# A change to a kernel

A Trainium2 kernel in raw Bass. Each change is traced through the code before it is run; then its result is given, and at the end why.

## The inputs

From the reference program:

~~~python
kernel_name = 'mk_adj_preln_d2_adj_r2_13f6dd'
~~~

The reference program's inputs, by name, type and shape:

~~~text
x: float32 [2048, 512]
adj: float32 [2048, 2048]
L0_gnn_adj_scaling_factor: float32 []
L0_gnn_weight: float32 [512, 512]
L0_gnn_wgt_alpha: float32 []
L0_gnn_act_alpha: float32 []
L0_gnn_act_alpha2: float32 []
~~~

## The kernel

This version passes the check below.

~~~python
import numpy as np
import concourse.bass as bass
from concourse import mybir
from contextlib import ExitStack
P = 128
N = 2048
D = 512
T = N // P
KD = D // P
W = N // 2
B = W // P
UNITS = 2 * T
PAIR = 2 * N
ACT_LEVELS = 2 ** 4 - 1
WGT_LEVELS = 2 ** 3 - 1
SA = 256.0
SG = 256.0
SZ = 32.0
GROUPS = (0, 4, 10, T)
MAGIC = 1.5 * 2.0 ** 23
EPS = 1e-5
SPILL = 7
def gnn_kernel(nc, x, adj, adj_scale, weight, wgt_alpha, act_alpha, act_alpha2, out):
    f32, f16 = mybir.dt.float32, mybir.dt.float16
    ALU, ACT = mybir.AluOpType, mybir.ActivationFunctionType
    ds = bass.ds
    ctx = ExitStack()
    with ctx:
        def sb(name, cols, dt=f32):
            return ctx.enter_context(nc.sbuf_tensor(name, [P, cols], dt))
        def pb(name, cols, dt=f32):
            return ctx.enter_context(nc.psum_tensor(name, [P, cols], dt))
        def sem(name):
            return ctx.enter_context(nc.semaphore(name))
        z_dram = nc.dram_tensor("z_spill", [T - SPILL, P, 2 * D], f16, kind="Internal").ap()
        at = sb("at", T * PAIR, f16)
        feat = sb("feat", T * D)
        featp = feat[:, :].bitcast(f16)
        small = sb("small", T * D, f16)
        a_in = sb("a_in", 4 * W)
        split = sb("split", 2 * 2 * W, f16)
        tmp = sb("tmp", 2 * D)
        tmpp = tmp[:, :].bitcast(f16)
        ident = sb("ident", P, f16)
        mean_of = sb("mean_of", P)
        scal = sb("scal", 4)
        rec = sb("rec", 4)
        cst = sb("cst", 8)
        c_act, c_sup, c_out, c_wgt = cst[:, 0:1], cst[:, 1:2], cst[:, 2:3], cst[:, 3:4]
        pos_magic, neg_magic = cst[:, 4:5], cst[:, 5:6]
        st = sb("st", 4 * 6)
        mv = sb("mv", T * 2)
        mv3 = mv[:, :].rearrange("p (t two) -> p t two", two=2)
        agg = sb("agg", 2)
        pause = sb("pause", 1)
        mean = sb("mean", T)
        var = sb("var", 2 * T)
        inv = sb("inv", 2 * T)
        nt1 = sb("nt1", 2 * T)
        nt2 = sb("nt2", 2 * T)
        rowsum = sb("rowsum", UNITS)
        mask = sb("mask", T)
        rd = sb("rd", T)
        cz = sb("cz", T)
        wstat = sb("wstat", 4)
        neg_mean = wstat[:, 2:3]
        def late(tile, off, cols, dt):
            v = at[:, tile * PAIR + off:tile * PAIR + off + cols * (2 if dt == f32 else 1)]
            return v.bitcast(f32) if dt == f32 else v
        acc = late(15, 0, N, f32)
        w_raw = late(14, 0, KD * D, f32)
        w_int = late(13, 0, KD * D, f16)
        hq = [late(13, 2048 + 1024 * k, 2 * D, f16) for k in range(2)]
        xq = [late(12, 2048 * k, 2 * D, f32) for k in range(2)]
        sq = [late(11, 2048 * k, 2 * D, f32) for k in range(2)]
        hT = [late(10, 1024 * k, 2 * D, f16) for k in range(2)]
        ps_t = [pb(f"ps_t{k}", W, f16) for k in range(2)]
        ps_u = pb("ps_u", 2 * D)
        ps_uh = ps_u[:, :].bitcast(f16)
        ps_p = pb("ps_p", 2 * D)
        ps_m = pb("ps_m", D)
        def t_bank(q, part):
            return ps_t[part][:, :] if q % 2 == 0 else ps_uh[:, part * W:(part + 1) * W]
        def sup_banks(m):
            return ps_u if m % 2 == 0 else ps_p
        scal_in = sem("scal_in")
        w_in = sem("w_in")
        x_in = [sem(f"x_in{n}") for n in range(T // 2)]
        a_arr = [sem(f"a_arr{k}") for k in range(4)]
        x1_stored = sem("x1_stored")
        z_stored = [sem("z_stored0"), sem("z_stored1")]
        z_back = [sem(f"z_back{k}") for k in range(T - SPILL)]
        x1_back = [sem("x1_back0"), sem("x1_back1")]
        out_stored = [sem("out_stored0"), sem("out_stored1")]
        consts = sem("consts")
        chain = sem("chain")
        cst_ready = sem("cst_ready")
        var_ready = sem("var_ready")
        sd_ready = sem("sd_ready")
        wst_ready = sem("wst_ready")
        neg_mean_ready = sem("neg_mean_ready")
        wst_ps = sem("wst_ps")
        w_ready = sem("w_ready")
        xq_ready = sem("xq_ready")
        hq_ready = sem("hq_ready")
        hT_ps = sem("hT_ps")
        hT_ready = sem("hT_ready")
        sup_ps = sem("sup_ps")
        sup_out = sem("sup_out")
        sup_clamped = sem("sup_clamped")
        sq_ready = sem("sq_ready")
        hi_ready = sem("hi_ready")
        lo_ready = sem("lo_ready")
        thi_ps = sem("thi_ps")
        tlo_ps = sem("tlo_ps")
        athi = sem("athi")
        atlo = sem("atlo")
        acc_done = sem("acc_done")
        col_ps = sem("col_ps")
        prod_done = sem("prod_done")
        prod_free = sem("prod_free")
        gt_ready = sem("gt_ready")
        ghi = sem("ghi")
        g_ready = sem("g_ready")
        sum_ready = sem("sum_ready")
        shi = sem("shi")
        slo = sem("slo")
        half_used = sem("half_used")
        zhi = sem("zhi")
        y_done = sem("y_done")
        block = ctx.enter_context(nc.Block())
        adj_cols = adj.rearrange("(j p) c -> p j c", p=P)
        x_tiles = x.rearrange("(t p) d -> p t d", p=P)
        out_tiles = out.rearrange("(t p) d -> p t d", p=P)
        feat3 = feat[:, :].rearrange("p (t d) -> p t d", d=D)
        def unit_in(k):
            return a_in[:, k * W:(k + 1) * W]
        def part(k, lo):
            return split[:, (2 * k + lo) * W:(2 * k + lo + 1) * W]
        def at_half(r, lo, h):
            return at[:, ds(r * PAIR + lo * N + h * W, W)]
        def at_block(r, lo, j):
            return at[:, ds(r * PAIR + lo * N + j * P, P)]
        def g_part(t, lo):
            return featp[:, ds(t * 2 * D + lo * D, D)]
        def z_part(j, lo):
            if j < SPILL:
                return small[:, (2 * j + lo) * D:(2 * j + lo + 1) * D]
            return g_part(j - SPILL, lo)
        @block.sync
        def _(sp):
            def load_x(n):
                sp.dma_start(feat3[:, 2 * n:2 * n + 2, :], x_tiles[:, 2 * n:2 * n + 2, :]).then_inc(x_in[n], 16)
            load_x(0)
            sp.dma_start(w_raw.rearrange("p (k d) -> p k d", d=D),
                         weight.rearrange("(k p) d -> p k d", p=P)).then_inc(w_in, 16)
            load_x(1)
            for n, v in enumerate((adj_scale, wgt_alpha, act_alpha, act_alpha2)):
                sp.dma_start(scal[:, n:n + 1], v.partition_broadcast(P)).then_inc(scal_in, 16)
            for n in range(2, T // 2):
                load_x(n)
            def rows(lot, k):
                sp.dma_start(unit_in(k), adj[ds((2 * lot + k // 2) * P, P), (k % 2) * W:(k % 2 + 1) * W])\
                  .then_inc(a_arr[k], 16)
            for k in range(4):
                rows(0, k)
            with sp.Fori(1, UNITS // 4) as lot:
                for k in range(4):
                    sp.wait_ge(hi_ready, 4 * lot + k - 3)
                    sp.wait_ge(lo_ready, 4 * lot + k - 3)
                    sp.wait_ge(acc_done, 4 * lot + k - 3)
                    rows(lot, k)
            def store_x1(n, t, k):
                sp.wait_ge(prod_free, 2 + t + k)
                if not (isinstance(n, int) and n == 0):
                    sp.wait_ge(x1_stored, 16 * n)
                sp.dma_start(out_tiles[:, ds(t, k), :], feat3[:, ds(t, k), :]).then_inc(x1_stored, 16)
            store_x1(0, 0, 4)
            store_x1(1, 4, 4)
            def columns(lot, k):
                sp.dma_start(unit_in(k).rearrange("p (j c) -> p j c", c=P),
                             adj_cols[:, (k % 2) * B:(k % 2 + 1) * B, ds((2 * lot + k // 2) * P, P)])\
                  .then_inc(a_arr[k], 16)
            for k in range(4):
                sp.wait_ge(hi_ready, UNITS - 3 + k)
                sp.wait_ge(lo_ready, UNITS - 3 + k)
                sp.wait_ge(acc_done, UNITS - 3 + k)
                columns(0, k)
            with sp.Fori(0, 4) as k:
                store_x1(k + 2, 2 * k + 8, 2)
            def spill(m, n):
                sp.wait_ge(prod_free, 18 + m + 1)
                sp.dma_start(z_dram[ds(m - SPILL, 1), :, :].rearrange("a p d -> p (a d)"),
                             tmpp[:, n * 2 * D:(n + 1) * 2 * D]).then_inc(z_stored[n], 16)
            def sum_lot(c, last, spills):
                for k in range(4):
                    if not last:
                        sp.wait_ge(slo, 4 * c + k + 1)
                        columns(c + 1, k)
                    if spills and k == 1:
                        spill(2 * c - 1, 1)
                if spills:
                    spill(2 * c, 0)
            with sp.Fori(0, 4) as c:
                sum_lot(c, False, False)
            with sp.Fori(4, 7) as c:
                sum_lot(c, False, True)
            sum_lot(7, True, True)
            spill(T - 1, 1)
            for k in range(T - SPILL):
                m = SPILL + k
                sp.wait_ge(half_used, UNITS - 1 if k < B else UNITS)
                sp.wait_ge(z_stored[m % 2], 16 * ((m - SPILL) // 2 + 1))
                sp.dma_start(featp[:, k * 2 * D:(k + 1) * 2 * D], z_dram[k]).then_inc(z_back[k], 16)
            def load_x1(t, n):
                sp.dma_start(a_in[:, n * D:(n + 1) * D], out[ds(t * P, P), :]).then_inc(x1_back[n], 16)
            def store_out(t, n):
                sp.wait_ge(prod_free, 34 + t + 1)
                sp.dma_start(out[ds(t * P, P), :], a_in[:, (2 + n) * D:(3 + n) * D]).then_inc(out_stored[n], 16)
            sp.wait_ge(slo, UNITS)
            sp.wait_ge(x1_stored, 16 * 6)
            for n in range(2):
                load_x1(n, n)
            with sp.Fori(0, T // 2 - 1) as c:
                for n in range(2):
                    store_out(2 * c + n, n)
                    load_x1(2 * c + n + 2, n)
            for n in range(2):
                store_out(T - 2 + n, n)
            for n in range(2):
                sp.wait_ge(out_stored[n], 16 * (T // 2))
        @block.gpsimd
        def _(pool):
            nc.gpsimd.memset(mean_of[:, :], 1.0 / P).then_inc(consts, 1)
            nc.gpsimd.memset(ident[:, :], 0.0).then_inc(consts, 1)
            pool.wait_ge(consts, 2)
            nc.gpsimd.affine_select(out=ident[:, :], in_=ident[:, :], compare_op=ALU.not_equal, fill=1.0,
                                    base=0, pattern=[[-1, P]], channel_multiplier=1).then_inc(consts, 1)
            def accumulate(lot, k, first):
                half = acc[:, (k % 2) * W:(k % 2 + 1) * W]
                pool.wait_ge(a_arr[k], 16 * (lot + 1))
                if first and k < 2:
                    nc.gpsimd.tensor_copy(half, unit_in(k)).then_inc(acc_done, 1)
                else:
                    pool.wait_ge(acc_done, 4 * lot + k - 1)
                    nc.gpsimd.tensor_tensor(half, half, unit_in(k), ALU.add).then_inc(acc_done, 1)
            for n in range(T // 2):
                pool.wait_ge(sup_out, n + 1)
                nc.gpsimd.tensor_scalar(sq[n % 2], sq[n % 2], MAGIC + ACT_LEVELS, MAGIC,
                                        ALU.min, ALU.max).then_inc(sup_clamped, 1)
                pool.wait_ge(sup_clamped, n + 1)
                nc.gpsimd.tensor_scalar(small[:, 2 * n * D:2 * (n + 1) * D], sq[n % 2], -MAGIC, 1.0,
                                        ALU.add, ALU.mult).then_inc(sq_ready, 1)
                if 2 <= n < 6:
                    accumulate(0, n - 2, True)
            with pool.Fori(1, UNITS // 4) as lot:
                for k in range(4):
                    accumulate(lot, k, False)
        @block.scalar
        def _(act):
            def root(n, a, b):
                act.wait_ge(var_ready, n)
                nc.scalar.activation(nt1[:, a:b] if isinstance(a, int) else nt1[:, ds(a, b)],
                                     var[:, a:b] if isinstance(a, int) else var[:, ds(a, b)],
                                     ACT.Sqrt).then_inc(sd_ready, 1)
            act.wait_ge(w_in, 16)
            nc.scalar.activation(w_int, w_raw, ACT.Copy, accum_out=wstat[:, 0:1]).then_inc(wst_ready, 1)
            act.wait_ge(wst_ps, 1)
            nc.scalar.activation(neg_mean, ps_m[:, 0:1], ACT.Copy, scale=-1.0 / (KD * D)).then_inc(neg_mean_ready, 1)
            act.wait_ge(neg_mean_ready, 1)
            nc.scalar.activation(w_int, w_raw, ACT.Square, bias=neg_mean,
                                 accum_out=wstat[:, 1:2]).then_inc(wst_ready, 1)
            root(1, GROUPS[0], GROUPS[1])
            root(2, T, T + 1)
            root(3, GROUPS[1], GROUPS[2])
            def hi_rows(u, q, lot):
                act.wait_ge(a_arr[q % 4], 16 * (lot + 1))
                if not (isinstance(u, int) and u < 2):
                    act.wait_ge(thi_ps, u - 1)
                    act.wait_ge(lo_ready, u - 1)
                nc.scalar.activation(part(q % 2, 0), unit_in(q % 4), ACT.Copy, scale=SA,
                                     accum_out=rowsum[:, ds(u, 1)]).then_inc(hi_ready, 1)
            def hi_columns(u, r, q):
                act.wait_ge(thi_ps, u + 1)
                nc.scalar.activation(at_half(r, 0, q % 2), t_bank(q, 0), ACT.Copy).then_inc(athi, 1)
            for n in range(T // 2 + 2):
                if n < T // 2:
                    if n == 3:
                        root(4, GROUPS[2], GROUPS[3])
                    act.wait_ge(xq_ready, n + 1)
                    if n >= 2:
                        act.wait_ge(hT_ps, n - 1)
                    nc.scalar.activation(hq[n % 2], xq[n % 2], ACT.Relu, bias=neg_magic).then_inc(hq_ready, 1)
                if 1 <= n <= T // 2:
                    m = n - 1
                    act.wait_ge(hT_ps, m + 1)
                    if m >= 2:
                        act.wait_ge(sup_ps, m - 1)
                    nc.scalar.activation(hT[m % 2], ps_t[m % 2][:, :], ACT.Copy).then_inc(hT_ready, 1)
                if n in (5, 6):
                    hi_rows(n - 5, n - 5, 0)
                if n >= 2:
                    m = n - 2
                    act.wait_ge(sup_ps, m + 1)
                    if m >= 2:
                        act.wait_ge(sq_ready, m - 1)
                    nc.scalar.activation(sq[m % 2], sup_banks(m)[:, :], ACT.Identity,
                                         bias=pos_magic, scale=c_sup).then_inc(sup_out, 1)
                if n == T // 2:
                    hi_columns(0, 0, 0)
            with act.Fori(0, (UNITS - 4) // 4) as b:
                for q in range(4):
                    u = 4 * b + q + 2
                    hi_rows(u, q + 2, b + (q + 2) // 4)
                    hi_columns(u - 1, 2 * b + (q + 1) // 2, q + 1)
            for u in (UNITS - 2, UNITS - 1):
                hi_rows(u, u % 4, u // 4)
                if u == UNITS - 1:
                    act.wait_ge(col_ps, 1)
                hi_columns(u - 1, (u - 1) // 2, u - 1)
            hi_columns(UNITS - 1, T - 1, 1)
            root(5, 0, T + 8)
            def g_hi(first, stored, tiles):
                act.wait_ge(x1_stored, stored)
                for n in range(tiles):
                    act.wait_ge(gt_ready, first + n + 1)
                    nc.scalar.activation(g_part(first + n, 0), tmp[:, (n % 2) * D:(n % 2 + 1) * D],
                                         ACT.Relu).then_inc(ghi, 1)
            def sum_hi(c, k):
                v = 4 * c + k
                act.wait_ge(sum_ready, v + 1)
                if not (isinstance(c, int) and v < 2):
                    act.wait_ge(half_used, v - 1)
                nc.scalar.activation(part(k % 2, 0), unit_in(k), ACT.Copy).then_inc(shi, 1)
            g_hi(0, 16, 4)
            root(6, T + 8, T + 10)
            with act.Fori(1, 3) as k:
                g_hi(4 * k, 32 * k, 4)
                root(6 + k, 2 * k + T + 8, 2)
            sum_hi(0, 0)
            sum_hi(0, 1)
            g_hi(12, 80, 2)
            root(9, T + 14, T + 16)
            g_hi(14, 96, 2)
            def z_hi(m, k, spilled):
                act.wait_ge(half_used, 2 * m + 2)
                if spilled == 2:
                    act.wait_ge(z_stored[k], 8 * (m - SPILL - 1 + k))
                dst = tmpp[:, k * 2 * D:k * 2 * D + D] if spilled else small[:, ds(m * 2 * D, D)]
                nc.scalar.activation(dst, ps_p[:, k * D:(k + 1) * D], ACT.Copy,
                                     scale=cz[:, ds(m, 1)]).then_inc(zhi, 1)
            def act_sums(c, first, spilled):
                if not first:
                    sum_hi(c, 0)
                    sum_hi(c, 1)
                    z_hi(2 * c - 1, 1, spilled)
                sum_hi(c, 2)
                sum_hi(c, 3)
                z_hi(2 * c, 0, spilled)
            act_sums(0, True, 0)
            with act.Fori(1, 4) as c:
                act_sums(c, False, 0)
            act_sums(4, False, 1)
            with act.Fori(5, T // 2) as c:
                act_sums(c, False, 2)
            z_hi(T - 1, 1, 2)
        @block.vector
        def _(dve):
            count = [0]
            def link(ins):
                count[0] += 1
                ins.then_inc(chain, 1)
                dve.wait_ge(chain, count[0])
            def link_at(base, ins):
                ins.then_inc(chain, 1)
                dve.wait_ge(chain, base + 1)
                return base + 1
            def newton(n, a, w, base, extra=None):
                s = (lambda t: t[:, ds(a, w)])
                dve.wait_ge(sd_ready, n)
                base = link_at(base, nc.vector.reciprocal(s(inv), s(nt1)))
                base = link_at(base, nc.vector.tensor_tensor(s(nt2), s(inv), s(inv), ALU.mult))
                base = link_at(base, nc.vector.tensor_tensor(s(nt2), s(nt2), s(var), ALU.mult))
                base = link_at(base, nc.vector.tensor_scalar(s(nt2), s(nt2), -0.5, 1.5, ALU.mult, ALU.add))
                return link_at(base, nc.vector.tensor_tensor(s(inv), s(inv), s(nt2), ALU.mult))
            link(nc.vector.memset(pos_magic, MAGIC))
            nc.vector.memset(neg_magic, -MAGIC).then_inc(prod_free, 2)
            def row_stats(n):
                dve.wait_ge(x_in[n], 16)
                for t in (2 * n, 2 * n + 1):
                    last = nc.vector.bn_stats(st[:, 6 * (t % 4):6 * (t % 4) + 6], feat[:, t * D:(t + 1) * D])
                link(last)
                for t in (2 * n, 2 * n + 1):
                    last = nc.vector.bn_aggr(mv[:, 2 * t:2 * t + 2], st[:, 6 * (t % 4):6 * (t % 4) + 6])
                link(last)
            def group_var(a, b):
                nc.vector.tensor_scalar(var[:, a:b], mv3[:, a:b, 1], EPS, None, ALU.add).then_inc(var_ready, 1)
            def group_scale(n, a, b):
                count[0] = newton(n, a, b - a, count[0])
                link(nc.vector.tensor_scalar(rd[:, a:b], inv[:, a:b], c_act, None, ALU.mult))
            def quantise(n):
                if n >= 2:
                    dve.wait_ge(hq_ready, n - 1)
                for k in range(2):
                    t = 2 * n + k
                    last = nc.vector.tensor_scalar(xq[n % 2][:, k * D:(k + 1) * D], feat[:, t * D:(t + 1) * D],
                                                   mv[:, 2 * t:2 * t + 1], rd[:, t:t + 1],
                                                   ALU.subtract, ALU.mult)
                link(last)
                nc.vector.tensor_scalar(xq[n % 2], xq[n % 2], float(ACT_LEVELS), MAGIC, ALU.min, ALU.add)\
                  .then_inc(xq_ready, 1)
            row_stats(0)
            row_stats(1)
            group_var(GROUPS[0], GROUPS[1])
            dve.wait_ge(scal_in, 64)
            link(nc.vector.reciprocal(rec[:, :], scal[:, :]))
            nc.vector.tensor_scalar(c_act, rec[:, 2:3], float(ACT_LEVELS), None, ALU.mult)
            link(nc.vector.tensor_scalar(c_sup, scal[:, 2:3], scal[:, 1:2], 1.0 / WGT_LEVELS, ALU.mult, ALU.mult))
            nc.vector.tensor_scalar(c_sup, c_sup, rec[:, 3:4], None, ALU.mult)
            link(nc.vector.tensor_scalar(c_out, rec[:, 0:1], scal[:, 0:1], scal[:, 3:4], ALU.mult, ALU.mult))
            link(nc.vector.tensor_scalar(c_out, c_out, 1.0 / (ACT_LEVELS * SA), None, ALU.mult))
            row_stats(2)
            dve.wait_ge(wst_ps, 2)
            nc.vector.tensor_scalar(var[:, T:T + 1], ps_m[:, 1:2], float(P) / float(D * D - 1), None, ALU.mult)\
              .then_inc(var_ready, 1)
            group_scale(1, GROUPS[0], GROUPS[1])
            quantise(0)
            quantise(1)
            dve.wait_ge(var_ready, 2)
            count[0] = newton(2, T, 1, count[0])
            link(nc.vector.tensor_scalar(c_wgt, inv[:, T:T + 1], rec[:, 1:2], float(WGT_LEVELS), ALU.mult, ALU.mult))
            link(nc.vector.tensor_scalar(w_raw, w_raw, neg_mean, c_wgt, ALU.add, ALU.mult))
            link(nc.vector.tensor_scalar(w_raw, w_raw, float(WGT_LEVELS), -float(WGT_LEVELS), ALU.min, ALU.max))
            nc.vector.tensor_scalar(w_int, w_raw, MAGIC, MAGIC, ALU.add, ALU.subtract).then_inc(w_ready, 1)
            row_stats(3)
            row_stats(4)
            group_var(GROUPS[1], GROUPS[2])
            row_stats(5)
            group_scale(3, GROUPS[1], GROUPS[2])
            quantise(2)
            row_stats(6)
            quantise(3)
            row_stats(7)
            group_var(GROUPS[2], GROUPS[3])
            quantise(4)
            group_scale(4, GROUPS[2], GROUPS[3])
            for n in range(5, T // 2):
                quantise(n)
            def lo_rows(u, q):
                dve.wait_ge(hi_ready, u + 1)
                if not (isinstance(u, int) and u < 2):
                    dve.wait_ge(tlo_ps, u - 1)
                nc.vector.scalar_tensor_tensor(part(q % 2, 1), unit_in(q % 4), SA, part(q % 2, 0),
                                               ALU.mult, ALU.subtract).then_inc(lo_ready, 1)
            def lo_columns(u, r, q):
                dve.wait_ge(tlo_ps, u + 1)
                nc.vector.tensor_copy(at_half(r, 1, q % 2), t_bank(q, 1)).then_inc(atlo, 1)
            def x1_tile(r, bank, base):
                dve.wait_ge(prod_done, r + 1)
                xr = feat[:, ds(r * D, D)]
                nc.vector.scalar_tensor_tensor(xr, bank, c_out, xr, ALU.mult, ALU.add).then_inc(prod_free, 1)
                dve.wait_ge(prod_free, r + 3)
                nc.vector.memset(pause[:, :], 0.0)
                base = link_at(base, nc.vector.bn_stats(st[:, 0:6], xr))
                nc.vector.memset(pause[:, :], 0.0)
                base = link_at(base, nc.vector.bn_aggr(agg[:, :], st[:, 0:6]))
                nc.vector.tensor_copy(mean[:, ds(r, 1)], agg[:, 0:1])
                return link_at(base, nc.vector.tensor_scalar(var[:, ds(T + r, 1)], agg[:, 1:2], EPS, None, ALU.add))
            PER_TILE = 3
            def dve_rows(b, base):
                for q in range(4):
                    u = 4 * b + q + 2
                    lo_rows(u, q + 2)
                    lo_columns(u - 1, 2 * b + (q + 1) // 2, q + 1)
                    if q == 1 and not isinstance(b, int):
                        x1_tile(b - 1, ps_p[:, ds(((b - 1) % 2) * D, D)], base)
            lo_rows(0, 0)
            lo_rows(1, 1)
            lo_columns(0, 0, 0)
            dve_rows(0, None)
            base = count[0]
            with dve.Fori(1, (UNITS - 4) // 4) as b:
                dve_rows(b, base + PER_TILE * (b - 1))
            count[0] = base + PER_TILE * ((UNITS - 4) // 4 - 1)
            for u in (UNITS - 2, UNITS - 1):
                lo_rows(u, u)
                if u == UNITS - 1:
                    dve.wait_ge(col_ps, 1)
                lo_columns(u - 1, (u - 1) // 2, u - 1)
                if u == UNITS - 2:
                    count[0] = x1_tile(T // 2 - 2, ps_p[:, 0:D], count[0])
            lo_columns(UNITS - 1, T - 1, 1)
            rs3 = rowsum[:, :].rearrange("p (t two) -> p t two", two=2)
            link(nc.vector.tensor_tensor(nt2[:, 0:T], rs3[:, :, 0], rs3[:, :, 1], ALU.add))
            link(nc.vector.tensor_scalar(nt2[:, 0:T], nt2[:, 0:T], 0.5 / SA, 1.0, ALU.mult, ALU.add))
            link(nc.vector.scalar_tensor_tensor(nt2[:, 0:T], ps_m[:, 8:8 + T], 0.5 * P, nt2[:, 0:T],
                                                ALU.mult, ALU.add))
            link(nc.vector.tensor_scalar(mask[:, :], nt2[:, 0:T], 0.0, None, ALU.is_gt))
            link(nc.vector.tensor_scalar(var[:, 0:T], nt2[:, 0:T], 1e-30, None, ALU.max))
            count[0] = x1_tile(T // 2 - 1, ps_p[:, D:2 * D], count[0])
            nc.vector.memset(pause[:, :], 0.0).then_inc(var_ready, 1)
            count[0] = newton(5, 0, T + 8, count[0])
            link(nc.vector.tensor_tensor(inv[:, 0:T], inv[:, 0:T], mask[:, :], ALU.mult))
            link(nc.vector.tensor_scalar(cz[:, :], inv[:, 0:T], 0.5 * SZ / (SA * SG), None, ALU.mult))
            link(nc.vector.scalar_tensor_tensor(rd[:, 0:8], inv[:, T:T + 8], SG, inv[:, 0:8], ALU.mult, ALU.mult))
            def g_tiles(first, tiles):
                for a in range(0, tiles, 2):
                    for n in range(2):
                        t = first + a + n
                        if not (isinstance(first, int) and t < 2):
                            dve.wait_ge(g_ready, t - 1)
                        nc.vector.tensor_scalar(tmp[:, n * D:(n + 1) * D], feat[:, ds(t * D, D)],
                                                mean[:, ds(t, 1)], rd[:, ds(t, 1)],
                                                ALU.subtract, ALU.mult).then_inc(gt_ready, 1)
                    for n in range(2):
                        t = first + a + n
                        dve.wait_ge(ghi, t + 1)
                        nc.vector.scalar_tensor_tensor(g_part(t, 1), tmp[:, n * D:(n + 1) * D], 0.0, g_part(t, 0),
                                                       ALU.max, ALU.subtract).then_inc(g_ready, 1)
            def x1_pair(k, base):
                r = 2 * k + 8
                for n in range(2):
                    base = x1_tile(r + n, ps_p[:, n * D:(n + 1) * D], base)
                nc.vector.memset(pause[:, :], 0.0).then_inc(var_ready, 1)
                base = newton(6 + k, T + r, 2, base)
                return link_at(base, nc.vector.scalar_tensor_tensor(
                    rd[:, ds(r, 2)], inv[:, ds(T + r, 2)], SG, inv[:, ds(r, 2)], ALU.mult, ALU.mult))
            PER_PAIR = 12
            def sum_unit(c, k, diag_half, base):
                i, h = 2 * c + k // 2, k % 2
                u = unit_in(k)
                dve.wait_ge(a_arr[k], 16 * (UNITS // 4 + c + 1))
                dve.wait_ge(athi, UNITS)
                base = link_at(base, nc.vector.scalar_tensor_tensor(u, u, SA, at_half(i, 0, h), ALU.mult, ALU.add))
                last = nc.vector.tensor_tensor(u, u, at_half(i, 1, h), ALU.add)
                if h == diag_half:
                    base = link_at(base, last)
                    diag = a_in[:, ds(k * W + (i - B * h) * P, P)]
                    last = nc.vector.scalar_tensor_tensor(diag, ident[:, :], 2 * SA, diag, ALU.mult, ALU.add)
                last.then_inc(sum_ready, 1)
                return base
            def sum_lo(c, k):
                dve.wait_ge(shi, 4 * c + k + 1)
                nc.vector.tensor_tensor(part(k % 2, 1), unit_in(k), part(k % 2, 0), ALU.subtract).then_inc(slo, 1)
            g_tiles(0, 4)
            base = x1_pair(0, count[0])
            assert base == count[0] + PER_PAIR
            with dve.Fori(1, 3) as k:
                g_tiles(4 * k, 4)
                x1_pair(k, base + PER_PAIR * (k - 1))
            base = base + 2 * PER_PAIR
            dve.wait_ge(consts, 3)
            base = sum_unit(0, 0, 0, base)
            base = sum_unit(0, 1, 0, base)
            sum_lo(0, 0)
            sum_lo(0, 1)
            g_tiles(12, 2)
            base = x1_pair(3, base)
            g_tiles(14, 2)
            def z_lo(m, k, spilled):
                dve.wait_ge(zhi, m + 1)
                if spilled:
                    hi, lo = tmpp[:, k * 2 * D:k * 2 * D + D], tmpp[:, k * 2 * D + D:(k + 1) * 2 * D]
                else:
                    hi, lo = small[:, ds(m * 2 * D, D)], small[:, ds(m * 2 * D + D, D)]
                nc.vector.scalar_tensor_tensor(lo, ps_p[:, k * D:(k + 1) * D], cz[:, ds(m, 1)], hi,
                                               ALU.mult, ALU.subtract).then_inc(prod_free, 1)
            def dve_sums(c, first, spilled, diag_half, base):
                if not first:
                    base = sum_unit(c, 0, diag_half, base)
                    base = sum_unit(c, 1, diag_half, base)
                    sum_lo(c, 0)
                base = sum_unit(c, 2, diag_half, base)
                if not first:
                    sum_lo(c, 1)
                    z_lo(2 * c - 1, 1, spilled)
                base = sum_unit(c, 3, diag_half, base)
                sum_lo(c, 2)
                sum_lo(c, 3)
                z_lo(2 * c, 0, spilled)
                return base
            PER_LOT = 6
            base = dve_sums(0, True, False, 0, base)
            with dve.Fori(1, 4) as c:
                dve_sums(c, False, False, 0, base + PER_LOT * (c - 1))
            base = base + 3 * PER_LOT
            with dve.Fori(4, T // 2) as c:
                dve_sums(c, False, True, 1, base + PER_LOT * (c - 4))
            z_lo(T - 1, 1, True)
            def out_tile(c, n):
                t = 2 * c + n
                dve.wait_ge(y_done, t + 1)
                dve.wait_ge(x1_back[n], 16 * (c + 1))
                if not (isinstance(c, int) and c == 0):
                    dve.wait_ge(out_stored[n], 16 * c)
                nc.vector.scalar_tensor_tensor(a_in[:, (2 + n) * D:(3 + n) * D], ps_p[:, n * D:(n + 1) * D],
                                               1.0 / (SA * SZ), a_in[:, n * D:(n + 1) * D],
                                               ALU.mult, ALU.add).then_inc(prod_free, 1)
            for n in range(2):
                out_tile(0, n)
            with dve.Fori(1, T // 2) as c:
                for n in range(2):
                    out_tile(c, n)
        @block.tensor
        def _(pe):
            pe.wait_ge(consts, 3)
            for n in range(2):
                pe.wait_ge(wst_ready, n + 1)
                nc.tensor.matmul(ps_m[:, n:n + 1], mean_of[:, :], wstat[:, n:n + 1], start=True, stop=True)\
                  .then_inc(wst_ps, 1)
            def support(m):
                pe.wait_ge(hT_ready, m + 1)
                if m >= 2:
                    pe.wait_ge(sup_out, m - 1)
                ps = sup_banks(m)
                for t in range(2):
                    for k in range(KD):
                        last = nc.tensor.matmul(ps[:, t * D:(t + 1) * D],
                                                hT[m % 2][:, (t * KD + k) * P:(t * KD + k + 1) * P],
                                                w_int[:, k * D:(k + 1) * D], start=(k == 0), stop=(k == KD - 1))
                last.then_inc(sup_ps, 1)
            for n in range(T // 2):
                pe.wait_ge(hq_ready, n + 1)
                if n >= 2:
                    pe.wait_ge(hT_ready, n - 1)
                for k in range(2 * KD):
                    last = nc.tensor.transpose(ps_t[n % 2][:, k * P:(k + 1) * P], hq[n % 2][:, k * P:(k + 1) * P],
                                               ident[:, :])
                last.then_inc(hT_ps, 1)
                if n == 0:
                    pe.wait_ge(w_ready, 1)
                else:
                    support(n - 1)
            def turn(u, q):
                for lo, ready, freed, done in ((0, hi_ready, athi, thi_ps), (1, lo_ready, atlo, tlo_ps)):
                    pe.wait_ge(ready, u + 1)
                    if not (isinstance(u, int) and u < 2):
                        pe.wait_ge(freed, u - 1)
                    for k in range(B):
                        last = nc.tensor.transpose(t_bank(q, lo)[:, k * P:(k + 1) * P],
                                                   part(q % 2, lo)[:, k * P:(k + 1) * P], ident[:, :])
                    last.then_inc(done, 1)
            pe.wait_ge(hT_ready, T // 2)
            turn(0, 0)
            support(T // 2 - 1)
            pe.wait_ge(sup_out, T // 2 - 1)
            turn(1, 1)
            pe.wait_ge(sup_out, T // 2)
            pe.wait_ge(sq_ready, T // 2)
            def layer0(r, bank, js):
                if js[0] == 0:
                    pe.wait_ge(prod_free, r + 1)
                    pe.wait_ge(athi, 2 * r + 2)
                    pe.wait_ge(atlo, 2 * r + 2)
                for j in js:
                    for lo in range(2):
                        last = nc.tensor.matmul(bank, at_block(r, lo, j),
                                                small[:, j * D:(j + 1) * D],
                                                start=(j == 0 and lo == 0), stop=(j == T - 1 and lo == 1))
                if js[-1] == T - 1:
                    last.then_inc(prod_done, 1)
            with pe.Fori(0, (UNITS - 4) // 4) as b:
                for q in range(4):
                    turn(4 * b + q + 2, q)
                    layer0(b, ps_p[:, ds((b % 2) * D, D)], list(range(4 * q, 4 * q + 4)))
            turn(UNITS - 2, 0)
            layer0(T // 2 - 1, ps_p[:, D:2 * D], list(range(0, 8)))
            turn(UNITS - 1, 1)
            pe.wait_ge(acc_done, UNITS)
            for j in range(T):
                last = nc.tensor.matmul(ps_m[:, 8 + j:9 + j], acc[:, j * P:(j + 1) * P], mean_of[:, 0:1],
                                        start=True, stop=True)
            last.then_inc(col_ps, 1)
            layer0(T // 2 - 1, ps_p[:, D:2 * D], list(range(8, T)))
            with pe.Fori(T // 4, T // 2) as c:
                for k in range(2):
                    layer0(2 * c + k, ps_p[:, k * D:(k + 1) * D], list(range(T)))
            def second(c, k, first):
                v, i, n = 4 * c + k, 2 * c + k // 2, k // 2
                if k % 2 == 0:
                    pe.wait_ge(prod_free, T + 1 + i)
                pe.wait_ge(slo, v + 1)
                for b in range(B):
                    j = (k % 2) * B + b
                    if first:
                        pe.wait_ge(g_ready, j + 1)
                    for lo, g_lo in ((0, 0), (0, 1), (1, 0)):
                        last = nc.tensor.matmul(ps_p[:, n * D:(n + 1) * D], part(k % 2, lo)[:, b * P:(b + 1) * P],
                                                g_part(j, g_lo), start=(j == 0 and lo + g_lo == 0),
                                                stop=(j == T - 1 and lo == 1))
                last.then_inc(half_used, 1)
            for k in range(4):
                second(0, k, k < 2)
            with pe.Fori(1, T // 2) as c:
                for k in range(4):
                    second(c, k, False)
            def third(c, n, first):
                i = 2 * c + n
                pe.wait_ge(prod_free, 2 * T + 1 + i)
                for j in range(T):
                    if first and j >= SPILL:
                        pe.wait_ge(z_back[j - SPILL], 16)
                    for lo, z_lo in ((0, 0), (0, 1), (1, 0)):
                        last = nc.tensor.matmul(ps_p[:, n * D:(n + 1) * D], at_block(i, lo, j), z_part(j, z_lo),
                                                start=(j == 0 and lo + z_lo == 0), stop=(j == T - 1 and lo == 1))
                last.then_inc(y_done, 1)
            third(0, 0, True)
            third(0, 1, False)
            with pe.Fori(1, T // 2) as c:
                for n in range(2):
                    third(c, n, False)
_INS = ["x", "adj", "L0_gnn_adj_scaling_factor", "L0_gnn_weight", "L0_gnn_wgt_alpha", "L0_gnn_act_alpha",
        "L0_gnn_act_alpha2"]
def kernel(**inputs):
    import concourse.bacc as bacc
    from concourse.bass_utils import run_bass_kernel_spmd
    nc = bacc.Bacc("TRN2", target_bir_lowering=False, num_devices=1)
    arrays, args = {}, []
    for name in _INS:
        a = np.ascontiguousarray(inputs[name])
        if a.ndim == 0:
            a = a.reshape(1)
        arrays[f"in_{name}"] = a
        args.append(nc.dram_tensor(f"in_{name}", a.shape, mybir.dt.from_np(a.dtype), kind="ExternalInput").ap())
    args.append(nc.dram_tensor("out_0", (N, D), mybir.dt.float32, kind="ExternalOutput").ap())
    gnn_kernel(nc, *args)
    r = run_bass_kernel_spmd(nc, [arrays], core_ids=[0])
    return r.results[0]["out_0"]
~~~

## The check

Each version is built for the chip and then run in the instruction-level simulator with its race detector on. The run must end, and the outputs must be finite and agree with the reference within bounds. A version can fail by a data race, a semaphore race, a deadlock, NaN or inf, wrong values, a read of memory that it has not written, or a refusal by the build. The simulator fills memory that was never written with NaN and refuses most reads of bytes that still belong to an earlier tile.

## Change 1, to the kernel above

~~~diff
--- before.py
+++ after.py
@@ -47,7 +47,7 @@
         rec = sb("rec", 4)
         cst = sb("cst", 8)
         c_act, c_sup, c_out, c_wgt = cst[:, 0:1], cst[:, 1:2], cst[:, 2:3], cst[:, 3:4]
-        pos_magic, neg_magic = cst[:, 4:5], cst[:, 5:6]
+        pos_magic, neg_magic, b_wgt = cst[:, 4:5], cst[:, 5:6], cst[:, 6:7]
         st = sb("st", 4 * 6)
         mv = sb("mv", T * 2)
         mv3 = mv[:, :].rearrange("p (t two) -> p t two", two=2)
@@ -61,6 +61,7 @@
         rowsum = sb("rowsum", UNITS)
         mask = sb("mask", T)
         rd = sb("rd", T)
+        shift = sb("shift", T)
         cz = sb("cz", T)
         wstat = sb("wstat", 4)
         neg_mean = wstat[:, 2:3]
@@ -100,7 +101,12 @@
         wst_ready = sem("wst_ready")
         neg_mean_ready = sem("neg_mean_ready")
         wst_ps = sem("wst_ps")
+        w_scaled = sem("w_scaled")
+        w_clipped = sem("w_clipped")
         w_ready = sem("w_ready")
+        c_wgt_ready = sem("c_wgt_ready")
+        shift_ready = sem("shift_ready")
+        xn_ready = sem("xn_ready")
         xq_ready = sem("xq_ready")
         hq_ready = sem("hq_ready")
         hT_ps = sem("hT_ps")
@@ -240,14 +246,15 @@
                 half = acc[:, (k % 2) * W:(k % 2 + 1) * W]
                 pool.wait_ge(a_arr[k], 16 * (lot + 1))
                 if first and k < 2:
-                    nc.gpsimd.tensor_copy(half, unit_in(k)).then_inc(acc_done, 1)
+                    nc.gpsimd.tensor_scalar(half, unit_in(k), 0.0, 1.0, ALU.add, ALU.mult).then_inc(acc_done, 1)
                 else:
                     pool.wait_ge(acc_done, 4 * lot + k - 1)
                     nc.gpsimd.tensor_tensor(half, half, unit_in(k), ALU.add).then_inc(acc_done, 1)
+            pool.wait_ge(w_clipped, 1)
+            nc.gpsimd.tensor_scalar(w_raw, w_raw, MAGIC, 1.0, ALU.add, ALU.mult).then_inc(w_ready, 1)
+            pool.wait_ge(w_ready, 1)
+            nc.gpsimd.tensor_scalar(w_int, w_raw, -MAGIC, 1.0, ALU.add, ALU.mult).then_inc(w_ready, 1)
             for n in range(T // 2):
-                pool.wait_ge(sup_out, n + 1)
-                nc.gpsimd.tensor_scalar(sq[n % 2], sq[n % 2], MAGIC + ACT_LEVELS, MAGIC,
-                                        ALU.min, ALU.max).then_inc(sup_clamped, 1)
                 pool.wait_ge(sup_clamped, n + 1)
                 nc.gpsimd.tensor_scalar(small[:, 2 * n * D:2 * (n + 1) * D], sq[n % 2], -MAGIC, 1.0,
                                         ALU.add, ALU.mult).then_inc(sq_ready, 1)
@@ -272,7 +279,6 @@
                                  accum_out=wstat[:, 1:2]).then_inc(wst_ready, 1)
             root(1, GROUPS[0], GROUPS[1])
             root(2, T, T + 1)
-            root(3, GROUPS[1], GROUPS[2])
             def hi_rows(u, q, lot):
                 act.wait_ge(a_arr[q % 4], 16 * (lot + 1))
                 if not (isinstance(u, int) and u < 2):
@@ -283,6 +289,19 @@
             def hi_columns(u, r, q):
                 act.wait_ge(thi_ps, u + 1)
                 nc.scalar.activation(at_half(r, 0, q % 2), t_bank(q, 0), ACT.Copy).then_inc(athi, 1)
+            def normalise(n):
+                if n == 0 or 2 * n in GROUPS:
+                    act.wait_ge(shift_ready, 1 + GROUPS.index(2 * n))
+                if n >= 2:
+                    act.wait_ge(hq_ready, n - 1)
+                nc.scalar.activation(xq[n % 2][:, 0:D], feat[:, 2 * n * D:(2 * n + 1) * D], ACT.Identity,
+                                     bias=shift[:, 2 * n:2 * n + 1],
+                                     scale=rd[:, 2 * n:2 * n + 1]).then_inc(xn_ready, 1)
+            normalise(0)
+            act.wait_ge(c_wgt_ready, 1)
+            nc.scalar.activation(w_raw, w_raw, ACT.Identity, bias=b_wgt, scale=c_wgt).then_inc(w_scaled, 1)
+            root(3, GROUPS[1], GROUPS[2])
+            normalise(1)
             for n in range(T // 2 + 2):
                 if n < T // 2:
                     if n == 3:
@@ -291,14 +310,16 @@
                     if n >= 2:
                         act.wait_ge(hT_ps, n - 1)
                     nc.scalar.activation(hq[n % 2], xq[n % 2], ACT.Relu, bias=neg_magic).then_inc(hq_ready, 1)
+                    if n + 2 < T // 2:
+                        normalise(n + 2)
                 if 1 <= n <= T // 2:
                     m = n - 1
                     act.wait_ge(hT_ps, m + 1)
                     if m >= 2:
                         act.wait_ge(sup_ps, m - 1)
                     nc.scalar.activation(hT[m % 2], ps_t[m % 2][:, :], ACT.Copy).then_inc(hT_ready, 1)
-                if n in (5, 6):
-                    hi_rows(n - 5, n - 5, 0)
+                if n in (6, 7):
+                    hi_rows(n - 6, n - 6, 0)
                 if n >= 2:
                     m = n - 2
                     act.wait_ge(sup_ps, m + 1)
@@ -334,11 +355,11 @@
                 nc.scalar.activation(part(k % 2, 0), unit_in(k), ACT.Copy).then_inc(shi, 1)
             g_hi(0, 16, 4)
             root(6, T + 8, T + 10)
+            sum_hi(0, 0)
+            sum_hi(0, 1)
             with act.Fori(1, 3) as k:
                 g_hi(4 * k, 32 * k, 4)
                 root(6 + k, 2 * k + T + 8, 2)
-            sum_hi(0, 0)
-            sum_hi(0, 1)
             g_hi(12, 80, 2)
             root(9, T + 14, T + 16)
             g_hi(14, 96, 2)
@@ -398,17 +419,21 @@
             def group_scale(n, a, b):
                 count[0] = newton(n, a, b - a, count[0])
                 link(nc.vector.tensor_scalar(rd[:, a:b], inv[:, a:b], c_act, None, ALU.mult))
+                nc.vector.scalar_tensor_tensor(shift[:, a:b], mv3[:, a:b, 0], -1.0, rd[:, a:b],
+                                               ALU.mult, ALU.mult).then_inc(shift_ready, 1)
             def quantise(n):
                 if n >= 2:
                     dve.wait_ge(hq_ready, n - 1)
-                for k in range(2):
-                    t = 2 * n + k
-                    last = nc.vector.tensor_scalar(xq[n % 2][:, k * D:(k + 1) * D], feat[:, t * D:(t + 1) * D],
-                                                   mv[:, 2 * t:2 * t + 1], rd[:, t:t + 1],
-                                                   ALU.subtract, ALU.mult)
-                link(last)
+                t = 2 * n + 1
+                link(nc.vector.tensor_scalar(xq[n % 2][:, D:2 * D], feat[:, t * D:(t + 1) * D],
+                                             mv[:, 2 * t:2 * t + 1], rd[:, t:t + 1], ALU.subtract, ALU.mult))
+                dve.wait_ge(xn_ready, n + 1)
                 nc.vector.tensor_scalar(xq[n % 2], xq[n % 2], float(ACT_LEVELS), MAGIC, ALU.min, ALU.add)\
                   .then_inc(xq_ready, 1)
+            def clip_support(m):
+                dve.wait_ge(sup_out, m + 1)
+                nc.vector.tensor_scalar(sq[m % 2], sq[m % 2], MAGIC, MAGIC + ACT_LEVELS, ALU.max, ALU.min)\
+                  .then_inc(sup_clamped, 1)
             row_stats(0)
             row_stats(1)
             group_var(GROUPS[0], GROUPS[1])
@@ -424,17 +449,18 @@
             nc.vector.tensor_scalar(var[:, T:T + 1], ps_m[:, 1:2], float(P) / float(D * D - 1), None, ALU.mult)\
               .then_inc(var_ready, 1)
             group_scale(1, GROUPS[0], GROUPS[1])
-            quantise(0)
-            quantise(1)
             dve.wait_ge(var_ready, 2)
             count[0] = newton(2, T, 1, count[0])
             link(nc.vector.tensor_scalar(c_wgt, inv[:, T:T + 1], rec[:, 1:2], float(WGT_LEVELS), ALU.mult, ALU.mult))
-            link(nc.vector.tensor_scalar(w_raw, w_raw, neg_mean, c_wgt, ALU.add, ALU.mult))
-            link(nc.vector.tensor_scalar(w_raw, w_raw, float(WGT_LEVELS), -float(WGT_LEVELS), ALU.min, ALU.max))
-            nc.vector.tensor_scalar(w_int, w_raw, MAGIC, MAGIC, ALU.add, ALU.subtract).then_inc(w_ready, 1)
+            nc.vector.tensor_scalar(b_wgt, neg_mean, c_wgt, None, ALU.mult).then_inc(c_wgt_ready, 1)
+            quantise(0)
             row_stats(3)
             row_stats(4)
             group_var(GROUPS[1], GROUPS[2])
+            dve.wait_ge(w_scaled, 1)
+            nc.vector.tensor_scalar(w_raw, w_raw, float(WGT_LEVELS), -float(WGT_LEVELS),
+                                    ALU.min, ALU.max).then_inc(w_clipped, 1)
+            quantise(1)
             row_stats(5)
             group_scale(3, GROUPS[1], GROUPS[2])
             quantise(2)
@@ -442,10 +468,15 @@
             quantise(3)
             row_stats(7)
             group_var(GROUPS[2], GROUPS[3])
+            clip_support(0)
             quantise(4)
             group_scale(4, GROUPS[2], GROUPS[3])
+            clip_support(1)
             for n in range(5, T // 2):
                 quantise(n)
+                clip_support(n - 3)
+            for m in range(5, T // 2):
+                clip_support(m)
             def lo_rows(u, q):
                 dve.wait_ge(hi_ready, u + 1)
                 if not (isinstance(u, int) and u < 2):
@@ -545,15 +576,15 @@
             g_tiles(0, 4)
             base = x1_pair(0, count[0])
             assert base == count[0] + PER_PAIR
-            with dve.Fori(1, 3) as k:
-                g_tiles(4 * k, 4)
-                x1_pair(k, base + PER_PAIR * (k - 1))
-            base = base + 2 * PER_PAIR
             dve.wait_ge(consts, 3)
             base = sum_unit(0, 0, 0, base)
             base = sum_unit(0, 1, 0, base)
             sum_lo(0, 0)
             sum_lo(0, 1)
+            with dve.Fori(1, 3) as k:
+                g_tiles(4 * k, 4)
+                x1_pair(k, base + PER_PAIR * (k - 1))
+            base = base + 2 * PER_PAIR
             g_tiles(12, 2)
             base = x1_pair(3, base)
             g_tiles(14, 2)
@@ -628,7 +659,7 @@
                                                ident[:, :])
                 last.then_inc(hT_ps, 1)
                 if n == 0:
-                    pe.wait_ge(w_ready, 1)
+                    pe.wait_ge(w_ready, 2)
                 else:
                     support(n - 1)
             def turn(u, q):
~~~

### Trace

**Step 1. The diff in order.**
- `b_wgt` names `cst[:, 6:7]`. `shift` is a new SBUF tensor of T fp32 columns. Five semaphores are new: `w_scaled`, `w_clipped`, `c_wgt_ready`, `shift_ready`, `xn_ready`.
- Pool: the first two `accumulate` copies become `tensor_scalar`. Pool rounds `w_raw` and writes `w_int` (`w_ready` reaches 2). Its clamp of `sq` is gone, along with its `sup_out` wait.
- ACT: `root(3)` moves later and `normalise(n)` writes the left half of `xq[n%2]`. ACT scales `w_raw`, `hi_rows` moves to n = 6, 7, and `sum_hi(0,0)` and `sum_hi(0,1)` move before the `Fori`.
- DVE: `shift` is computed in `group_scale`, and `quantise` does only the right half and waits on `xn_ready`. `clip_support(m)` waits on `sup_out` and increments `sup_clamped`. The weight chain is split, and `sum_unit`/`sum_lo` of lot 0 move before the `Fori`.
- PE: waits for `w_ready` 2.

**Step 2. Space.** In bytes per partition: `at` 131072, `feat` 32768, `small` 16384, `a_in` 16384, `split` 8192, `tmp` 4096, `ident` 256 and `mean_of` 512 make 209664. The small tensors come to 1212, and `shift` adds 64, giving 210940. The Trainium skill's SBUF page gives about 208 KiB usable, 212992, so about 2 KB remain. Semaphores go from 71 to 76 of 256 on the core, of which some are reserved.

**Step 3. Weight chain.** Could ACT scale `w_raw` before its inputs exist? `c_wgt` is linked before `b_wgt` is issued, and `b_wgt` carries `then_inc(c_wgt_ready, 1)`. `neg_mean` reaches DVE through Square, `wst_ready` 2 and `wst_ps` 2. ACT then increments `w_scaled`, DVE clips and increments `w_clipped`, and Pool adds MAGIC, waits `w_ready` 1 and writes `w_int`. PE waits for 2. Every handover has a wait. The operands are fp32 SBUF or [P,1] pointers, which are legal.

**Step 4. `normalise` indices.** GROUPS is (0, 4, 10, 16). n=0 waits `shift_ready` 1, n=2 (tile 4) waits 2, and n=5 (tile 10) waits 3. n=1 uses group one. `rd` is linked before `shift` is issued, and the `shift` increment covers both for ACT. For the overwrite of `xq[n%2]`, both writers wait `hq_ready` n-1, which is Relu n-2. The DVE min/add waits `xn_ready` n+1 and its own link. Closed.

**Step 5. Do the early waits advance?**
- DVE `quantise(0)` needs `xn_ready` 1. ACT issues `normalise(0)` before its `c_wgt_ready` wait, so it arrives.
- DVE then does `row_stats(3)`, `row_stats(4)` and `group_var` (`var_ready` 3), and waits `w_scaled`. ACT gives it, then takes `root(3)` and `normalise(1)`.
- `quantise(1)` and `group_scale(3)` pass, so `shift_ready` is 2, which ACT iteration 0 needs for `normalise(2)`.
- `quantise(2)`, `quantise(3)`, then `clip_support(0)` needs `sup_out` 1. That comes at the end of ACT iteration 2, which needs `xq_ready` 3 and `sup_ps` 1. Both are available.
- `quantise(4)` needs `hq_ready` 3 and `xn_ready` 5, both from iteration 2. `group_scale(4)` needs `root(4)` at the head of iteration 3. `normalise(5)` in that iteration then gets `shift_ready` 3.
- `clip_support(1)` needs `sup_out` 2, the end of iteration 3.

This stretch advances.

**Step 6. Middle trips.** DVE n=5, 6, 7 runs `quantise(n)` then `clip_support(n - 3)`, that is 2, 3, 4. `clip_support(4)` needs `sup_out` 5, ACT iteration 6, which needs `xq_ready` 7 and `sq_ready` 3. `sq_ready` 3 follows `sup_clamped` 3 from `clip_support(2)`. It advances, and so does `hi_rows(0, 0, 0)` in iteration 6, whose rows were loaded without conditions.

**Step 7. Last trips.** DVE then runs `for m in range(5, T // 2): clip_support(m)`, m = 5, 6, 7. Who supplies `sup_out` 8 for m=7?
- ACT increments `sup_out` for m at iteration n = m+2, after `act.wait_ge(sup_ps, m + 1)`. For m=7 that is n=9 and `sup_ps` 8.
- PE's loop over n = 0..7 calls `support(n - 1)` for n ≥ 1, so supports 0 to 6 give `sup_ps` 7. The eighth is `support(T // 2 - 1)`, placed after `turn(0, 0)`.
- `turn(0, 0)` has two passes. The first waits `hi_ready` 1, which ACT gave at iteration 6. The second takes `(1, lo_ready, atlo, tlo_ps)` and runs `pe.wait_ge(ready, u + 1)`, so `lo_ready` 1.
- `lo_ready` is incremented only in DVE's `lo_rows`. The first call, `lo_rows(0, 0)`, stands after the whole clip loop in DVE's stream.

**Step 8. Is the cycle real?** DVE stands at `dve.wait_ge(sup_out, 8)` before `lo_rows(0, 0)`. PE stands at `lo_ready` 1 before `support(7)`. ACT at n=9 stands at `sup_ps` 8 before incrementing `sup_out`. Could another instruction raise any of the three? `sup_out` is incremented only at the ACT line, seven times by the end of n=8. `sup_ps` is incremented only by `support`. `lo_ready` is incremented only by `lo_rows`. Each engine's sequencer takes its stream in order, so none passes its wait. The removed arrangement kept the `sup_out` wait on Pool, and DVE reached `lo_rows(0, 0)` without it. The cycle is new and does not depend on timing.

**Step 9. Does ACT get as far as n=9?** At n=8 it needs `hT_ps` 8, `sup_ps` 6 and 7, and `sq_ready` 5. `sq_ready` 5 follows `sup_clamped` 5 from `clip_support(4)`. `hi_columns(0, 0, 0)` needs `thi_ps` 1, which PE's first pass of `turn(0, 0)` gives once `hT_ready` is 8. So ACT reaches n=9 and stops there. DVE passes m=5 and m=6 with `sup_out` 6 and 7, and stops at m=7.

**Step 10. Remaining places.** The `sq` reuse is ordered: ACT waits `sq_ready` m-1, and Pool's read follows DVE's clip through `sup_clamped`. MAX then MIN gives the same clamp. Pool's replaced copies write the same `acc` halves with finite arithmetic. The moved `sum_unit(0, 0)` and `sum_unit(0, 1)` stand after `athi` UNITS, and their `columns(0, k)` loads depend on stores up to tile 7, done before. The chain base runs on through `base`, so the loop counts stay consistent. None of this is reached before the stop.

**Step 11. Weighing.** One certain fault stands: the cycle DVE `sup_out` 8, PE `lo_ready` 1, ACT `sup_ps` 8, on every schedule. No race, illegal operand or unwritten read was found ahead of it. The forecast is that the run stops with engines waiting on each other at the end of the support phase.

Verdict before the run: it deadlocks (chance of passing: 2 in 100).

### Result

The version deadlocked.

~~~text
DeadlockException: Deadlock detected!
simulate(): machine quiescent with 26 timeline(s) still parked — deadlock:
  core 0 I-1120: parked on SemWait { wait: SyncWait { sync_type: semaphore, id: 149, ant_name: Some("sup_out"), wait_mode: sem_ge_imm, wait_value: Some(8), wait_reg: None }, receive_overhead_ns: 7 }
  core 0 I-2271: parked on SemWait { wait: SyncWait { sync_type: semaphore, id: 153, ant_name: Some("lo_ready"), wait_mode: sem_ge_imm, wait_value: Some(1), wait_reg: None }, receive_overhead_ns: 29 }
[cut]
~~~

## Trying a fix

Steps 7 and 8 found it: I-1120 parked on `sup_out` 8 is `clip_support(7)`, and I-2271 parked on `lo_ready` 1 is the second pass of `turn(0, 0)`. A repair must issue `lo_rows(0, 0)` before that clip; the earlier clips may stay where they are.

~~~diff
--- before.py
+++ after.py
@@ -476,5 +476,5 @@
                 quantise(n)
                 clip_support(n - 3)
-            for m in range(5, T // 2):
+            for m in range(5, T // 2 - 1):
                 clip_support(m)
             def lo_rows(u, q):
@@ -508,4 +508,5 @@
             lo_rows(0, 0)
             lo_rows(1, 1)
+            clip_support(T // 2 - 1)
             lo_columns(0, 0, 0)
             dve_rows(0, None)
~~~

`lo_rows(0, 0)` and `lo_rows(1, 1)` need only `hi_ready` 1 and 2, which ACT gives at n = 6 and 7. PE then reaches `support(7)`, ACT raises `sup_out` to 8, and the moved clip lets Pool raise `sq_ready` to 8 before layer 0. No chain count or space changes. The remaining risk is a fault that the stop hid, in the moved `sum_unit` calls or in the rounding of `normalise`; their waits and bases look consistent. Chance of passing: 88 in 100.

The patched version passed the check.

The pass confirms the order in which DVE now issues the last clip; the patched version was not run on a chip. The patch cures the cycle. It holds `lo_columns(0, 0, 0)`, which needs only `tlo_ps` 1, behind `sup_out` 8. "A repair must issue `lo_rows(0, 0)` before that clip" is too strong: by the code, `support(T // 2 - 1)` moved ahead of `turn(0, 0)` would break the cycle too, though untried.

## Why change 1 failed

The deciding rule comes from the code: each engine's block meets its waits in program order. Before the change the clamp's `sup_out` waits stood on Pool, so DVE reached `lo_rows(0, 0)` without them, although PE already had `turn(0, 0)` ahead of the last support. A chip would hang too (not run); the Trainium skill's page on debugging hangs lists unsatisfiable semaphore waits as a cause.

The trace in hindsight. The trace's forecast was right. Steps 7 and 8 decided it, and step 9 showed that ACT reaches n = 9.

Step 2 is false in "Semaphores go from 71 to 76 of 256". The listed `sem(...)` calls make 66 before the change and 71 after it. The limit is still not reached, so the verdict is untouched. Its byte total of 210940 recounts correctly.

Step 10 is false in "None of this is reached before the stop". The `sq` reuse, the clips for m = 0 to 6 and Pool's replaced copies (n = 2 and 3 in its loop) all run before DVE stops; the moved `sum_unit` calls and their chain base lie beyond the stop. Step 3 is loose in calling the operands fp32 SBUF or pointers, since the output `w_int` is fp16. Step 1 is loose in saying that `quantise` does only the right half, since its min and add still run over both halves. None of these touches the verdict.

The doubts closed in steps 3, 4, 6 and 10 about the weight chain, `shift`, the clamp order and the moved `sum_unit` calls are settled for the simulator, since the patched version differs from the failing one only in where the clip for m = 7 stands.

To carry over. When a blocking wait moves from one engine's stream to another's, check for each trip, the last included, that nothing the producer needs for it, directly or through another engine, stands later in the new stream; here only the eighth trip closed the cycle.
